# A change to a kernel

A Trainium2 kernel in raw Bass. Each change is traced through the code before it is run; then its result is given, and at the end why.

## The inputs

From the reference program:

~~~python
kernel_name = 'mk_decoder_preln_d1_seqx_r8_90b70a'
~~~

The reference program's inputs, by name, type and shape:

~~~text
x: float32 [8, 56, 128]
ctx_1024: float32 [8, 1500, 128]
L0_attn_W_kv: float32 [128, 32]
L0_attn_g_kv: float32 [32]
L0_attn_W_kdec: float32 [32, 128]
L0_attn_W_vdec: float32 [32, 128]
L0_attn_W_q: float32 [128, 64]
L0_attn_W_qdec: float32 [64, 128]
L0_attn_W_krope: float32 [128, 512]
L0_attn_W_qrope: float32 [64, 512]
L0_attn_W_o: float32 [128, 128]
L0_xattn_projection: float32 [32, 128]
L0_ffn_W_router: float32 [128, 8]
L0_ffn_W_up: float32 [8, 128, 512]
L0_ffn_W_down: float32 [8, 512, 128]
L0_ffn_W_sh_up: float32 [128, 512]
L0_ffn_W_sh_down: float32 [512, 128]
~~~

## The kernel

This version passes the check below. Parts that the changes do not touch are left out, as marked.

~~~python
from contextlib import ExitStack
import concourse.bass as bass
from concourse import mybir
import numpy as np
F32 = mybir.dt.float32
F32R = mybir.dt.float32r
U32 = mybir.dt.uint32
ALU = mybir.AluOpType
ACT = mybir.ActivationFunctionType
AX_X = mybir.AxisListType.X
B, T, D = 8, 56, 128
H, HD, RD = 16, 8, 32
KVR, QR = 32, 64
L, M = 1500, 32
E, HID = 8, 512
LN_EPS, RMS_EPS, XN_EPS, TOPK_EPS = 1e-5, 1e-6, 1e-6, 1e-6
SLOT = 64
PAIRS = B // 2
QK = HD + RD
HP = H // 2
VW = HD + 1
NT = B * T
GR = 4
CT = -(-L // 128)
GL = CT * 32
CW = D + 2
RING = 2
CHUNKS = HID // 128
NCH = (E + 1) * CHUNKS
PIECE = 6
NPC = NCH // PIECE
PPP = 2 * NPC // PAIRS
LATE = 3
LATE_AT = (3, 11, 19)
WARM = 3
WARM_KV, WARM_KT = 4, 2
WARM_RFQ, WARM_Y3, WARM_Y3T = 2, 10, 3
NEG = -3.0e38
W128 = dict(xpad=PAIRS * 128, ident=128, wkv=KVR, wq=QR, proj=M, krope=H * RD, wo=D, router=E, mask=T, cos=RD, sin=RD, iota=E)
COL = {}
for _k, _n in W128.items():
    COL[_k] = (sum(v for v in list(W128.values())[:len(COL)]), _n)
N_X = W128["xpad"]
N_A = N_X + sum(W128[k] for k in ("ident", "wkv", "wq", "proj"))
N_W = sum(W128.values())
def decoder_layer(nc, pack128, wqcat, pack32, ctx_nat, ctx_tr, w_up, w_down, share, out):
    with ExitStack() as stack:
        def sb(name, shape, dt=F32):
            return stack.enter_context(nc.sbuf_tensor(name, shape, dt))
        def sem(name):
            return stack.enter_context(nc.semaphore(name))
        pk = sb("pk", [128, N_W])
        identr = sb("identr", [128, 128], F32R)
        maskr = sb("maskr", [128, T], F32R)
        wqc = sb("wqc", [QR, H * QK])
        p32 = sb("p32", [KVR, 2 * H * HD + 1])
        ctxs = sb("ctxs", [128, 2 * CT * 2 * CW], F32R)
        craw = sb("craw", [128, RING * (GR * GL + CT * CW)])
# ... lines 59 to 73 left out
        vv = sb("vv", [128, B, HP, 2 * VW])
        rt = [sb(f"rt{i}", [128, H, RD]) for i in range(2)]
        qtok = sb("qtok", [128, H, SLOT])
        ktok = sb("ktok", [128, H, SLOT])
        qT = sb("qT", [128, HP, 128])
        kT = sb("kT", [128, HP, 128])
        sm = sb("sm", [128, 2, HP, T])
        mx = sb("mx", [128, 2, HP])
        pr = sb("pr", [128, HP, 2, SLOT])
        pT = sb("pT", [128, HP, 128])
        rs = sb("rs", [128, H])
        at = sb("at", [128, H, HD])
        atT = sb("atT", [128, 128])
        x1 = sb("x1", [128, PAIRS, 128])
        y2 = sb("y2", [128, 128])
        y2T = sb("y2T", [128, 128])
        rfq = sb("rfq", [M, 128])
        rf = sb("rf", [128, GL])
# ... lines 92 to 106 left out
        RA = stack.enter_context(nc.psum_tensor("RA", [128, 2, 512], F32))
        RB = stack.enter_context(nc.psum_tensor("RB", [128, 2, 512], F32))
        M0 = stack.enter_context(nc.psum_tensor("M0", [128, 512], F32))
        X0 = stack.enter_context(nc.psum_tensor("X0", [128, 512], F32))
        C0 = stack.enter_context(nc.psum_tensor("C0", [128, 512], F32))
        K0 = stack.enter_context(nc.psum_tensor("K0", [128, 512], F32))
        cb = craw[:, 0:E * NT].rearrange("p (e t) -> p e t", e=E)
        hf = craw[:, E * NT:(E + 4) * NT].rearrange("p (k t) -> p k t", k=4)
        hh, hl = (ctxs[:, k * 4 * NT:(k + 1) * 4 * NT].rearrange("p (k t) -> p k t", k=4) for k in range(2))
        rl = [a[:, :, :].rearrange("p h d -> p (h d)")[:, 0:NT] for a in rt]
        ot = qT[:, :, :].rearrange("p j t -> p (j t)")[:, 0:2 * NT].rearrange("p (k t) -> p k t", k=2)
        cT = kT[0:E, 0:4, :]
        acc = kT[:, 4:8, :].rearrange("p q (i t) -> p (q i) t", i=2)
        accv = acc[:, :, 0:T]
        fin = y1
        kvt, kvsq, kvn = (x1[:, k, :].rearrange("p (q d) -> p q d", q=PAIRS) for k in range(3))
        kvl, kvh = kvlh[0:M, :], kvlh[M:2 * M, :]
        ctxn = craw[:, RING * GR * GL:].rearrange("p (r d) -> p r d", r=RING)
        ctxtv = craw[:, 0:RING * GR * GL].rearrange("p (r g t) -> p r g t", r=RING, g=GR)
        ctxsv = ctxs[:, :].rearrange("p (r j k d) -> p r j k d", r=2, j=CT, k=2)
        ubank = [RA[:, 0, :], RA[:, 1, :], RB[:, 0, :], RB[:, 1, :]]
        obank = [C0[:, :], K0[:, :]]
        fbank = [a[:, 0:256].rearrange("p (q d) -> p q d", q=2) for a in (X0, M0)]
        def on_pool(c):
            return c % 8 in (1, 3, 7) and c < NCH - CHUNKS
        def low_count(c):
            return sum(on_pool(k) == on_pool(c) for k in range(c + 1))
        def wait_low(engine, c):
            engine.wait_ge(S["hlp"] if on_pool(c) else S["hlv"], low_count(c))
        def tiles(b):
            return ctxn[:, b % RING, :].rearrange("p (j d) -> p j d", j=CT)
        def col(name):
            a, n = COL[name]
            return pk[:, a:a + n]
        ident = col("ident")
        xin = col("xpad").rearrange("p (q d) -> p q d", q=PAIRS)
        s_x, s_inA, s_inB, s_out = sem("s_x"), sem("s_inA"), sem("s_inB"), sem("s_out")
        s_share = sem("s_share")
        s_cb = [sem("s_cb0"), sem("s_cb1")]
        s_cn = [sem(f"s_cn{i}") for i in range(RING)]
        s_ct = [sem(f"s_ct{i}") for i in range(RING)]
        s_w = [sem("s_w0"), sem("s_w1")]
        names = """pads ln_stat ln_mean ln_eps ln_pow y1 yT qc kvtok kvcp kvsq kvss kvms kvpow kvn kvtp kvnT v vv
            pq pk rq rk qadd kadd qtp ktp qT kT sc idm smx sub prb ptp pT pv rsum atn atp atT wo x1 y2 y2tp y2T
            rfqp rfq xo den drec x2 y3 y3tp y3T y3l cs rf rft fh rfs ch cl ck kvl kvh kvs wh wl lg en one prbs topv topx topf dsum drc selc cmb
            cmtp cT up rl h hh hlv hlp dn ot acc0 acc7 accd accp ftp fin""".split()
        S = {n: sem("s_" + n) for n in names}
        block = stack.enter_context(nc.Block())
        @block.sync
        def _(sp):
            sp.dma_start(pk[:, 0:N_X], pack128[:, 0:N_X]).then_inc(s_x, 16)
            sp.dma_start(pk[:, N_X:N_A], pack128[:, N_X:N_A]).then_inc(s_inA, 16)
            def context_t(b):
                if b >= RING:
                    sp.wait_ge(S["cs"], b - RING + 1)
                sp.dma_start(ctxtv[:, b % RING, :, :], ctx_tr[b]).then_inc(s_ct[b % RING], 16)
            def context_n(b):
                if b >= RING:
                    sp.wait_ge(S["cl"], b - RING + 1)
                sp.dma_start(ctxn[:, b % RING, :], ctx_nat[b]).then_inc(s_cn[b % RING], 16)
            def weights(k):
                if k >= 2:
                    sp.wait_ge(S["wl"], k - 1)
                src = w_up if k < NPC else w_down
                j = k % NPC
                sp.dma_start(wraw[:, k % 2, :, :], src[:, j * PIECE:(j + 1) * PIECE, :]).then_inc(s_w[k % 2], 16)
            context_t(0)
            sp.dma_start(pk[:, N_A:N_W], pack128[:, N_A:N_W]).then_inc(s_inB, 16)
            sp.dma_start(wqc[:, :], wqcat).then_inc(s_inB, 16)
            sp.dma_start(p32[:, :], pack32).then_inc(s_inB, 16)
# ... lines 177 to 196 left out
        def _(pe):
            def slots(a, b):
                return a[:, b // 2, (b % 2) * SLOT:(b % 2) * SLOT + SLOT]
            def ctx_scores(b):
                pe.wait_ge(s_ct[b % RING], 16 * (b // RING + 1))
                if b >= 1:
                    pe.wait_ge(S["rf"], b)
                for g in range(GR):
                    mm = pe.matmul(C0[M * g:M * (g + 1), 0:GL], col("proj"), ctxtv[:, b % RING, g, :], start=True, stop=True)
                mm.then_inc(S["cs"], 1)
            def ctx_sums(b, half):
                if half == 0:
                    pe.wait_ge(S["rfs"], b + 1)
                    pe.wait_ge(S["cl"], b + 1)
                    if b >= 1:
                        pe.wait_ge(S["kvs"], b)
                for j in range(half * CT // 2, (half + 1) * CT // 2):
                    mm = pe.matmul(K0[0:2 * M, 0:2 * CW], rfs[:, j, :, :].rearrange("p k m -> p (k m)"),
                                   ctxsv[:, b % 2, j, :, :].rearrange("p k d -> p (k d)"), start=(j == 0), stop=(j == CT - 1))
                if half == 1:
                    mm.then_inc(S["ck"], 1)
            def keep_warm(n):
                for _ in range(n):
                    pe.matmul(K0[:, 0:128], ident, ident, start=True, stop=True)
            def queries(p):
                if p >= 1:
                    pe.wait_ge(S["sub"], 2 * p)
                for g in range(2):
                    mm = pe.matmul(RA[:, g, 0:8 * QK], qcT[:, p, :], wqc[:, g * 8 * QK:(g + 1) * 8 * QK], start=True, stop=True)
                mm.then_inc(S["pq"], 1)
            def key_heads(g):
                return RB[:, g, 0:8 * QK].rearrange("p (h d) -> p h d", h=8)
            def queries_turned(p):
                pe.wait_ge(S["qadd"], p + 1)
                pe.wait_ge(S["rq"], 3 * (p + 1))
                for j in range(HP):
                    mm = pe.transpose(RA[:, j // 4, (j % 4) * 128:(j % 4 + 1) * 128],
                                      qtok[:, 2 * j:2 * j + 2, :].rearrange("p h d -> p (h d)"), ident)
                mm.then_inc(S["qtp"], 1)
            def rope_keys(p):
                if p >= 1:
                    pe.wait_ge(S["pT"], 2 * p)
                for g in range(2):
                    pe.matmul(key_heads(g)[:, :, HD:QK], yT[:, p, :], col("krope")[:, g * 256:(g + 1) * 256], start=True, stop=True)
            def content_keys(p):
                for g in range(2):
                    mm = pe.matmul(key_heads(g)[:, :, 0:HD], kvnT[:, p, :], p32[:, g * 64:(g + 1) * 64], start=True, stop=True)
                mm.then_inc(S["pk"], 1)
            def heads_turned(p):
                pe.wait_ge(S["atn"], p + 1)
                pe.transpose(M0[:, 144:272], at[:, :, :].rearrange("p h d -> p (h d)"), ident).then_inc(S["atp"], 1)
            def attn_out(p):
                pe.wait_ge(S["atT"], p + 1)
                pe.matmul(M0[:, 272:400], atT[:, :], col("wo"), start=True, stop=True).then_inc(S["wo"], 1)
            def y2_transpose(p):
                pe.wait_ge(S["y2"], p + 1)
                if p >= 1:
                    pe.wait_ge(S["y3T"], 2 * p)
                pe.transpose(X0[:, 0:128], y2[:, :], ident).then_inc(S["y2tp"], 1)
            def query_features(p):
                pe.wait_ge(S["y2T"], p + 1)
                pe.matmul(X0[0:M, 128:256], col("proj"), y2T[:, :], start=True, stop=True).then_inc(S["rfqp"], 1)
            def cross_out(p):
                pe.wait_ge(S["rfq"], p + 1)
                pe.wait_ge(S["kvs"], 2 * p + 2)
                for i in range(2):
                    mm = pe.matmul(X0[i * SLOT:(i + 1) * SLOT, 256:256 + D + 1], rfq[:, i * SLOT:(i + 1) * SLOT],
                                   kvs[:, 2 * p + i, :], start=True, stop=True)
                mm.then_inc(S["xo"], 1)
            def y3_transpose(p):
                pe.wait_ge(S["y3"], p + 1)
                pe.transpose(X0[:, 0:128], y3[:, :], ident).then_inc(S["y3tp"], 1)
            pe.wait_ge(S["pads"], 1)
            for _ in range(WARM):
                pe.matmul(K0[:, :], vv[:, 0:2, :, :].rearrange("p b j d -> p (b j d)")[:, 0:128],
# ... lines 272 to 281 left out
            mm.then_inc(S["kvtok"], 1)
            pe.matmul(RA[0:QR, 0, :], col("wq"), yT[:, :, :].rearrange("p q t -> p (q t)"), start=True, stop=True).then_inc(S["kvtok"], 1)
            pe.wait_ge(s_inB, 48)
            pe.wait_ge(S["kvnT"], 1)
# ... lines 286 to 288 left out
            pe.wait_ge(S["kvn"], 1)
            for p in range(PAIRS):
                mm = pe.transpose(M0[0:KVR, p * 128:(p + 1) * 128], kvn[:, p, :], ident)
            mm.then_inc(S["kvtp"], 1)
            keep_warm(WARM_KV)
            pe.wait_ge(S["kvnT"], 2)
            content_keys(0)
            queries_turned(0)
            wv = p32[:, H * HD:2 * H * HD].rearrange("p (j o d) -> p j o d", j=HP, o=2)
            for b in range(B):
                for o in range(2):
                    mm = pe.matmul(M0[64 * o:64 * o + 64, b * 64:(b + 1) * 64], slots(kvnT, b), wv[:, :, o, :],
                                   start=True, stop=True)
            mm.then_inc(S["v"], 1)
            for p in range(PAIRS):
                for j in range(HP):
                    if j % (HP // 2) == 0:
                        pe.wait_ge(S["kadd"], 2 * p + 1 + j // (HP // 2))
                    mm = pe.transpose(RB[:, j // 4, (j % 4) * 128:(j % 4 + 1) * 128],
                                      ktok[:, 2 * j:2 * j + 2, :].rearrange("p h d -> p (h d)"), ident)
                    if j % (HP // 2) == HP // 2 - 1:
                        mm.then_inc(S["ktp"], 1)
                if p >= 1:
                    heads_turned(p - 1)
                if p >= 1:
                    ctx_scores(2 * p + 1)
                    attn_out(p - 1)
                if p >= 2:
                    y3_transpose(p - 2)
                if p == 0:
                    keep_warm(WARM_KT)
                pe.wait_ge(S["qT"], p + 1)
                if p == 0:
                    pe.wait_ge(S["idm"], 2)
                for o in range(2):
                    r = slice(64 * o, 64 * o + SLOT)
                    for j in range(HP):
                        if o == 0 and j % (HP // 2) == 0:
                            pe.wait_ge(S["kT"], 2 * p + 1 + j // (HP // 2))
                        for i in range(2):
                            mm = pe.matmul(RA[i * SLOT:(i + 1) * SLOT, o, j * T:(j + 1) * T],
                                           qT[r, j, i * SLOT:(i + 1) * SLOT], kT[r, j, i * SLOT:i * SLOT + T],
                                           start=(j == 0), stop=False)
                    mm = pe.matmul(RA[:, o, 0:HP * T], identr[:, :], maskr[:, :].unsqueeze(1).broadcast_to([128, HP, T]),
                                   start=False, stop=True)
                    mm.then_inc(S["sc"], 1)
                    if o == 0:
                        ctx_sums(2 * p, 0)
# ... lines 337 to 344 left out
                if p >= 1:
                    cross_out(p - 1)
                pe.wait_ge(S["prb"], 2 * (p + 1))
                for j in range(HP):
                    mm = pe.transpose(RB[:, j // 4, (j % 4) * 128:(j % 4 + 1) * 128],
                                      pr[:, j, :, :].rearrange("p o t -> p (o t)"), ident)
                    if j % (HP // 2) == HP // 2 - 1:
                        mm.then_inc(S["ptp"], 1)
                ctx_sums(2 * p + 1, 0)
                if p < PAIRS - 1:
# ... lines 355 to 358 left out
                if p >= 1:
                    pe.wait_ge(S["x1"], p)
                for j in range(HP):
                    if j % (HP // 2) == 0:
                        pe.wait_ge(S["pT"], 2 * p + 1 + j // (HP // 2))
                    for i in range(2):
                        mm = pe.matmul(M0[i * SLOT:(i + 1) * SLOT, j * 2 * VW:(j + 1) * 2 * VW],
                                       pT[:, j, i * SLOT:(i + 1) * SLOT], vv[:, 2 * p + i, j, :], start=True, stop=True)
                mm.then_inc(S["pv"], 1)
                if p < PAIRS - 1:
                    queries_turned(p + 1)
# ... lines 370 to 374 left out
            def product_high(bank, wh, wl, xh, first):
                pe.matmul(bank, wh, xh, start=first, stop=False)
                pe.matmul(bank, wl, xh, start=False, stop=False)
            def product_low(bank, wh, xl, last):
                return pe.matmul(bank, wh, xl, start=False, stop=last)
            def tokens(a, b0, b1):
                return a.rearrange("p q (i t) -> p (q i) t", i=2)[:, b0:b1, 0:T]
            def up_high(c, b0, b1):
                if c % PIECE == 0:
                    pe.wait_ge(S["wl"], c // PIECE + 1)
                product_high(ubank[c % 4][:, b0 * T:b1 * T], wuh[:, c, :], wul[:, c, :], tokens(y3h[:, :, :], b0, b1), True)
            def up_low(c, b0, b1):
                return product_low(ubank[c % 4][:, b0 * T:b1 * T], wuh[:, c, :], tokens(y3l[:, :, :], b0, b1), True)
            def up(c):
                if c >= 4:
                    pe.wait_ge(S["h"], c - 3)
                up_high(c, 0, B)
                up_low(c, 0, B).then_inc(S["up"], 1)
            def router(p):
                return pe.matmul(M0[:, p * E:(p + 1) * E], y3T[:, p, :], col("router"), start=True, stop=True)
            def down(c):
                e, j = divmod(c, CHUNKS)
                if j == 0 and e >= 2:
                    pe.wait_ge(S["acc0"], 1) if e == 2 else pe.wait_ge(S["ot"], e - 2)
                if c % PIECE == 0:
                    pe.wait_ge(S["wl"], NPC + c // PIECE + 1)
                pe.wait_ge(S["hh"], c + 1)
                bank = obank[e % 2][:, 0:NT]
                product_high(bank, wdh[:, c, :], wdl[:, c, :], hh[:, c % 4, :], j == 0)
                wait_low(pe, c)
                product_low(bank, wdh[:, c, :], hl[:, c % 4, :], j == CHUNKS - 1).then_inc(S["dn"], 1)
            p, done = PAIRS - 1, B - 2
            for c in range(4):
                up_high(c, 0, done)
            pe.wait_ge(S["y3l"], p)
            for c in range(4):
                up_low(c, 0, done)
            y2_transpose(p)
            for q in range(p):
# ... lines 414 to 423 left out
            for c in range(4):
                up_high(c, done, B)
                if c == 0:
                    pe.wait_ge(S["y3l"], PAIRS)
                up_low(c, done, B).then_inc(S["up"], 1)
            for c in range(NCH):
                down(c)
# ... lines 431 to 433 left out
                    pe.wait_ge(S["cmb"], 1)
                    for p in range(PAIRS):
                        mm = pe.transpose(X0[0:E, p * 128:(p + 1) * 128], sel[:, 4, p, :], ident)
                    mm.then_inc(S["cmtp"], 1)
            for p in range(PAIRS):
                pe.wait_ge(S["accd"], p // 2 + 1)
                mm = pe.transpose(fbank[p // 2][:, p % 2, :], acc[:, 2 * p:2 * p + 2, :].rearrange("p b t -> p (b t)"), ident)
                mm.then_inc(S["ftp"], 1)
        @block.scalar
        def _(act):
            def copy(dst, src, after, n, done, scale=1.0):
                act.wait_ge(S[after], n)
                act.activation(dst, src, ACT.Copy, scale=scale).then_inc(S[done], 1)
            def flat(a):
                return a.rearrange("p a b -> p (a b)")
            def ctx_exp(b):
                act.wait_ge(S["cs"], b + 1)
                if b >= 1:
                    act.wait_ge(S["rft"], b)
                act.activation(rf[:, :], C0[:, 0:GL], ACT.Exp,
                               scale=float(D) ** -0.5).then_inc(S["rf"], 1)
            def ctx_low(b):
                if b >= 1:
                    act.wait_ge(S["kvs"], b)
                copy(kvl[:, :], K0[M:2 * M, 0:2 * CW], "ck", b + 1, "kvl")
            def ctx_high(b):
                act.wait_ge(s_cn[b % RING], 16 * (b // RING + 1))
                if b >= 2:
                    act.wait_ge(S["ck"], b - 1)
                act.activation(ctxsv[:, b % 2, :, 0, :], tiles(b), ACT.Copy).then_inc(S["ch"], 1)
            def weights_high(k):
                act.wait_ge(s_w[k % 2], 16 * (k // 2 + 1))
                j = k % NPC
                act.activation((wuh if k < NPC else wdh)[:, j * PIECE:(j + 1) * PIECE, :], wraw[:, k % 2, :, :],
                               ACT.Copy).then_inc(S["wh"], 1)
            def y3_copies(p):
                copy(y3T[:, p, :], X0[:, 0:128], "y3tp", p + 1, "y3T")
                copy(y3h[:, p, :], X0[:, 0:128], "y3tp", p + 1, "y3T")
            def query_exp(p):
                act.wait_ge(S["rfqp"], p + 1)
                if p >= 1:
                    act.wait_ge(S["xo"], p)
                act.activation(rfq[:, :], X0[0:M, 128:256], ACT.Exp, scale=float(D) ** -0.5).then_inc(S["rfq"], 1)
            copy(flat(yT[:, :, :]), M0[:, :], "yT", 1, "qc")
            ctx_exp(0)
            copy(flat(qcT[:, :, :]), RA[0:QR, 0, :], "kvtok", 2, "kvnT")
            act.wait_ge(s_inB, 48)
            copy(flat(kvnT[:, :, :]), M0[0:KVR, :], "kvtp", 1, "kvnT", scale=p32[:, 256:257])
            def turned_queries(p):
                if p >= 1:
                    act.wait_ge(S["sc"], 2 * p)
                copy(flat(qT[:, :, :]), flat(RA[:, :, :]), "qtp", p + 1, "qT")
            ctx_high(0)
            def half(dst, g, after, p, done):
                copy(flat(dst[:, g * HP // 2:(g + 1) * HP // 2, :]), RB[:, g, :], after, 2 * p + g + 1, done)
            def probabilities(p, o):
                if o == 0:
                    act.wait_ge(S["pads"], 2)
                    if p >= 1:
                        act.wait_ge(S["ptp"], 2 * p)
                act.wait_ge(S["sub"], 2 * p + o + 1)
                act.activation(pr[:, :, o, 0:T], sm[:, o, :, :], ACT.Exp, scale=float(QK) ** -0.5).then_inc(S["prb"], 1)
            turned_queries(0)
            for p in range(PAIRS):
                if p >= 1:
                    act.wait_ge(S["sc"], 2 * p)
                half(kT, 0, "ktp", p, "kT")
                if p >= 1:
                    copy(atT[:, :], M0[:, 144:272], "atp", p, "atT")
                half(kT, 1, "ktp", p, "kT")
                ctx_exp(2 * p + 1)
                ctx_high(2 * p + 1)
                if p < PAIRS - 1:
                    weights_high(PPP * p)
                if p >= 2:
                    y3_copies(p - 2)
                probabilities(p, 0)
                if p >= 1:
                    copy(y2T[:, :], X0[:, 0:128], "y2tp", p, "y2T")
                    query_exp(p - 1)
                ctx_low(2 * p)
                probabilities(p, 1)
                if p < PAIRS - 1:
                    weights_high(PPP * p + 1)
                if p >= 1:
                    act.wait_ge(S["pv"], p)
                half(pT, 0, "ptp", p, "pT")
                half(pT, 1, "ptp", p, "pT")
                if p < PAIRS - 1:
                    ctx_exp(2 * p + 2)
                    ctx_high(2 * p + 2)
                    turned_queries(p + 1)
                    ctx_low(2 * p + 1)
                    weights_high(PPP * p + 2)
            p = PAIRS - 1
            y3_copies(p - 1)
            copy(atT[:, :], M0[:, 144:272], "atp", p + 1, "atT")
            ctx_low(2 * p + 1)
            copy(y2T[:, :], X0[:, 0:128], "y2tp", p + 1, "y2T")
            query_exp(p)
            y3_copies(p)
            def relu(c):
                act.wait_ge(S["up"], c + 1)
                if c >= 2:
                    act.wait_ge(S["h"], c - 1)
                act.activation(rl[c % 2], ubank[c % 4][:, 0:NT], ACT.Relu).then_inc(S["rl"], 1)
            def hidden_high(c):
                act.wait_ge(S["h"], c + 1)
                if c >= 4:
                    act.wait_ge(S["dn"], c - 3)
                act.activation(hh[:, c % 4, :], hf[:, c % 4, :], ACT.Copy).then_inc(S["hh"], 1)
# ... lines 545 to 548 left out
            for c in range(1, NCH):
# ... lines 550 to 553 left out
                if c == 6:
                    copy(flat(cT[:, :, :]), X0[0:E, :], "cmtp", 1, "cT")
            hidden_high(NCH - 1)
        @block.gpsimd
        def _(pool):
            pool.memset(mhalf[:, :], -0.5)
            pool.memset(vv[:, :, :, :], 0.0).then_inc(S["pads"], 1)
            pool.memset(qtok[:, :, QK:SLOT], 0.0)
            pool.memset(ktok[:, :, QK:SLOT], 0.0)
            pool.memset(pr[:, :, :, T:SLOT], 0.0).then_inc(S["pads"], 1)
            def power(dst, src, after, n, done):
                pool.wait_ge(S[after], n)
                pool.tensor_tensor(dst, src, mhalf[:, 0:src.shape[1]], ALU.pow).then_inc(S[done], 1)
            pool.wait_ge(S["pads"], 2)
            power(rstd[:, 0, :], vpe[:, 0, :], "ln_eps", 1, "ln_pow")
            power(kvrs[:, :], kvms[:, :], "kvms", 1, "kvpow")
            def low(dst, src, high, done):
                pool.tensor_tensor(dst, src, high.bitcast(F32), ALU.subtract).then_inc(S[done], 1)
            def query_sum(p):
                pool.wait_ge(S["rq"], 3 * (p + 1))
                pool.tensor_tensor(qtok[:, :, HD:QK], rt[0][:, :, :], rt[1][:, :, :], ALU.add).then_inc(S["qadd"], 1)
            def ctx_lows(b):
                pool.wait_ge(S["ch"], b + 1)
                low(ctxsv[:, b % 2, :, 1, :], tiles(b), ctxsv[:, b % 2, :, 0, :], "cl")
            def weights_low(k):
                pool.wait_ge(S["wh"], k + 1)
                h, l = (wuh, wul) if k < NPC else (wdh, wdl)
                j = k % NPC
                low(l[:, j * PIECE:(j + 1) * PIECE, :], wraw[:, k % 2, :, :], h[:, j * PIECE:(j + 1) * PIECE, :], "wl")
            def ln_power(k, p):
                power(rstd[:, k, p:p + 1], vpe[:, k, p:p + 1], "ln_eps", 2 * p + k + 1, "ln_pow")
            query_sum(0)
            ctx_lows(0)
            for p in range(PAIRS):
                if p >= 1:
                    ln_power(1, p - 1)
                ctx_lows(2 * p + 1)
                if p < PAIRS - 1:
                    weights_low(PPP * p)
                    weights_low(PPP * p + 1)
                    query_sum(p + 1)
                if p >= 1:
                    ln_power(2, p - 1)
                if p < PAIRS - 1:
                    ctx_lows(2 * p + 2)
                    weights_low(PPP * p + 2)
            ln_power(1, PAIRS - 1)
            ln_power(2, PAIRS - 1)
            def add_expert(e):
                pool.wait_ge(S["ot"], e)
                if e == 1:
                    pool.wait_ge(S["acc0"], 1)
                else:
                    pool.wait_ge(S["accp"], e - 1)
                pool.tensor_tensor(accv, accv, ot[:, e % 2, :].rearrange("p (b t) -> p b t", b=B),
                                   ALU.add).then_inc(S["accp"], 1)
            for c in range(NCH):
                if on_pool(c):
                    pool.wait_ge(S["hh"], c + 1)
                    if c >= 4:
                        pool.wait_ge(S["dn"], c - 3)
                    low(hl[:, c % 4, :], hf[:, c % 4, :], hh[:, c % 4, :], "hlp")
                if c % CHUNKS == CHUNKS - 1 and 3 * CHUNKS - 1 <= c < NCH - 1:
# ... lines 617 to 620 left out
        def _(v):
            count = {}
            def step(ins, name):
                ins.then_inc(S[name], 1)
                count[name] = count.get(name, 0) + 1
            def own(name):
                v.wait_ge(S[name], count[name])
            def bcast(a, shape):
                return a.unsqueeze(len(a.shape)).broadcast_to(shape)
            def high(dst, src):
                return v.tensor_copy(dst, src)
            def low(dst, src, h):
                return v.tensor_tensor(dst, src, h.bitcast(F32), ALU.subtract)
            def features_turned(b):
                v.wait_ge(S["rf"], b + 1)
                if b >= 1:
                    own("rfs")
                step(v.transpose(rft[:, :, :].rearrange("p j m -> p (j m)"), rf[:, :]), "rft")
            def features_high(b):
                if b >= 1:
                    v.wait_ge(S["ck"], b)
                own("rft")
                step(high(rfs[:, :, 0, :], rft[:, :, :]), "fh")
            def features_low(b):
                own("fh")
                step(low(rfs[:, :, 1, :], rft[:, :, :], rfs[:, :, 0, :]), "rfs")
            def ctx_total_features(b):
                v.wait_ge(S["kvl"], b + 1)
                step(v.tensor_tensor(kvh[:, :], K0[0:M, 0:2 * CW], kvl[:, :], ALU.add), "kvh")
            def ctx_total(b):
                own("kvh")
                step(v.tensor_tensor(kvs[:, b, :], kvh[:, 0:D + 1], kvh[:, CW:CW + D + 1], ALU.add), "kvs")
            def y3_low(p):
                v.wait_ge(S["y3T"], 2 * p + 2)
                step(low(y3l[:, p, :], y3T[:, p, :], y3h[:, p, :]), "y3l")
            def ln_stats(x, k, p):
                step(v.bn_stats(stats[:, k, p, :], x), "ln_stat")
            def ln_mean(k, p):
                own("ln_stat")
                step(v.bn_aggr(mv[:, k, p, :], stats[:, k, p, :]), "ln_mean")
            def ln_eps(k, p0, p1):
                own("ln_mean")
                step(v.tensor_scalar(vpe[:, k, p0:p1], mv[:, k, p0:p1, 1], LN_EPS, None, ALU.add), "ln_eps")
            def ln_apply(dst, x, k, p):
                return v.tensor_scalar(dst, x, mv[:, k, p, 0:1], rstd[:, k, p:p + 1], ALU.subtract, ALU.mult)
            v.wait_ge(s_x, 16)
            for p in range(PAIRS):
# ... lines 668 to 674 left out
            v.wait_ge(s_inA, 16)
            step(high(identr[:, :], ident), "idm")
            v.wait_ge(S["kvtok"], 1)
            step(v.tensor_copy(kvt[:, :, :].rearrange("p a b -> p (a b)"), X0[:, 0:PAIRS * KVR]), "kvcp")
            own("kvcp")
            step(v.tensor_tensor(kvsq[:, :, :], kvt[:, :, :], kvt[:, :, :], ALU.mult), "kvsq")
            own("kvsq")
            step(v.tensor_reduce(kvss[:, :], kvsq[:, :, :], AX_X, ALU.add), "kvss")
            own("kvss")
            step(v.tensor_scalar(kvms[:, :], kvss[:, :], 1.0 / KVR, RMS_EPS, ALU.mult, ALU.add), "kvms")
            v.wait_ge(S["kvpow"], 1)
            step(v.tensor_tensor(kvn[:, :, :], kvt[:, :, :], bcast(kvrs[:, :], [128, PAIRS, KVR]), ALU.mult), "kvn")
            v.wait_ge(S["pads"], 2)
            v.memset(vv[0:64, :, :, HD:HD + 1], 1.0)
            v.memset(vv[64:128, :, :, VW + HD:VW + HD + 1], 1.0)
            def heads(region):
                return region[:, :, 0:8 * QK].rearrange("p g (h d) -> p g h d", h=8)
            c4 = [128, 2, 8, RD]
            half = [128, 2, 8, RD // 2]
            cosed, sined = (a[:, :, :].rearrange("p (g h) d -> p g h d", g=2) for a in rt)
            def table(name, a, b, shape):
                return col(name)[:, a:b].unsqueeze(1).unsqueeze(1).broadcast_to(shape)
            def times_cos(region):
                v.tensor_tensor(cosed, heads(region)[:, :, :, HD:QK], table("cos", 0, RD, c4), ALU.mult)
            def times_sin(region, k, done):
                a, b = (0, 16) if k == 0 else (16, 0)
                step(v.tensor_tensor(sined[:, :, :, a:a + 16], heads(region)[:, :, :, HD + b:HD + b + 16],
                                     table("sin", a, a + 16, half), ALU.mult), done)
            def content(region, tok, done):
                th = tok[:, :, :].rearrange("p (g h) d -> p g h d", g=2)
                step(v.tensor_copy(th[:, :, :, 0:HD], heads(region)[:, :, :, 0:HD]), done)
            def attn_sums(p):
                v.wait_ge(S["pv"], p + 1)
                step(v.reciprocal(rs[:, :], M0[:, 0:HP * 2 * VW].rearrange("p (h d) -> p h d", h=H)[:, :, HD]), "rsum")
            def attn_norm(p):
                own("rsum")
                if p >= 1:
                    v.wait_ge(S["atp"], p)
                step(v.tensor_tensor(at[:, :, :], M0[:, 0:HP * 2 * VW].rearrange("p (h d) -> p h d", h=H)[:, :, 0:HD],
                                     bcast(rs[:, :], [128, H, HD]), ALU.mult), "atn")
            def residual1(p):
                v.wait_ge(S["wo"], p + 1)
                step(v.tensor_tensor(x1[:, p, :], M0[:, 272:400], xin[:, p, :], ALU.add), "x1")
            def stats1(p):
                own("x1")
                ln_stats(x1[:, p, :], 1, p)
            def norm2(p):
                v.wait_ge(S["ln_pow"], 2 * p + 2)
                if p >= 1:
                    v.wait_ge(S["y2tp"], p)
                step(ln_apply(y2[:, :], x1[:, p, :], 1, p), "y2")
            def cross_sums(p):
                v.wait_ge(S["xo"], p + 1)
                step(v.tensor_scalar(den[:, 0:1], X0[:, 256 + D:257 + D], XN_EPS * float(M) ** 0.5, None, ALU.add), "den")
            def cross_recip():
                own("den")
                step(v.reciprocal(den[:, 1:2], den[:, 0:1]), "drec")
            def residual2(p):
                own("drec")
                step(v.scalar_tensor_tensor(out=x2[:, p, :], in0=X0[:, 256:256 + D], scalar=den[:, 1:2], in1=x1[:, p, :],
                                            op0=ALU.mult, op1=ALU.add), "x2")
            def stats2(p):
                own("x2")
                ln_stats(x2[:, p, :], 2, p)
            def norm3(p):
                v.wait_ge(S["ln_pow"], 2 * p + 3)
                if p >= 1:
                    v.wait_ge(S["y3tp"], p)
                step(ln_apply(y3[:, :], x2[:, p, :], 2, p), "y3")
            v.wait_ge(s_inB, 48)
            step(high(maskr[:, :], col("mask")), "idm")
            v.wait_ge(S["pq"], 1)
            times_cos(RA)
            times_sin(RA, 0, "rq")
            times_sin(RA, 1, "rq")
            content(RA, qtok, "rq")
            for p in range(PAIRS):
                v.wait_ge(S["qadd"], p + 1)
                if p >= 1:
                    v.wait_ge(S["ktp"], 2 * p)
                v.wait_ge(S["pk"], p + 1)
                times_cos(RB)
                if p >= 2:
                    norm3(p - 2)
                times_sin(RB, 0, "rk")
                if p >= 1:
                    attn_sums(p - 1)
                times_sin(RB, 1, "rk")
                if p >= 1:
                    attn_norm(p - 1)
                content(RB, ktok, "rk")
                own("rk")
                for g in range(2):
                    heads_g = slice(g * H // 2, (g + 1) * H // 2)
                    step(v.tensor_tensor(ktok[:, heads_g, HD:QK], rt[0][:, heads_g, :], rt[1][:, heads_g, :], ALU.add), "kadd")
                if p >= 1:
                    ctx_total_features(2 * p - 1)
                features_turned(2 * p)
                if p >= 1:
                    ctx_total(2 * p - 1)
                features_high(2 * p)
                features_low(2 * p)
                if p == 0:
                    v.wait_ge(S["v"], 1)
                    for o in range(2):
                        src = M0[64 * o:64 * o + 64, :].rearrange("p (b j d) -> p b j d", b=B, j=HP)
                        ins = v.tensor_copy(vv[64 * o:64 * o + 64, :, :, o * VW:o * VW + HD], src)
                    step(ins, "vv")
                if p >= 1:
# ... lines 784 to 787 left out
                if p >= 1:
                    v.wait_ge(S["prb"], 2 * p)
                wide = [128, HP, T]
                for o in range(2):
                    v.wait_ge(S["sc"], 2 * p + o + 1)
                    scores = RA[:, o, 0:HP * T].rearrange("p (j t) -> p j t", j=HP)
                    step(v.tensor_reduce(mx[:, o, :], scores, AX_X, ALU.max), "smx")
                    own("smx")
                    step(v.tensor_tensor(sm[:, o, :, :], scores, bcast(mx[:, o, :], wide), ALU.subtract), "sub")
                    if o == 0 and p >= 1:
                        norm2(p - 1)
                features_turned(2 * p + 1)
                ctx_total_features(2 * p)
                features_high(2 * p + 1)
                ctx_total(2 * p)
                features_low(2 * p + 1)
                if p < PAIRS - 1:
                    v.wait_ge(S["pq"], p + 2)
                    v.wait_ge(S["qtp"], p + 1)
                    own("kadd")
                    times_cos(RA)
                if p >= 1:
                    cross_sums(p - 1)
                if p < PAIRS - 1:
                    times_sin(RA, 0, "rq")
                if p >= 1:
                    cross_recip()
                if p < PAIRS - 1:
                    times_sin(RA, 1, "rq")
                if p >= 1:
                    residual2(p - 1)
                if p < PAIRS - 1:
                    content(RA, qtok, "rq")
                if p >= 1:
                    stats2(p - 1)
                if p >= 2:
                    y3_low(p - 2)
                if p >= 1:
                    ln_mean(2, p - 1)
                    ln_eps(2, p - 1, p)
            p = PAIRS - 1
            norm3(p - 1)
            attn_sums(p)
            attn_norm(p)
            residual1(p)
            stats1(p)
            ln_mean(1, p)
            ln_eps(1, p, p + 1)
            y3_low(p - 1)
            norm2(p)
            ctx_total_features(2 * p + 1)
# ... lines 839 to 847 left out
            def hidden(c):
                v.wait_ge(S["rl"], c + 1)
                if c >= 4:
                    v.wait_ge(S["hh"], c - 3)
                    wait_low(v, c - 4)
                step(v.scalar_tensor_tensor(out=hf[:, c % 4, :], in0=ubank[c % 4][:, 0:NT], scalar=0.0, in1=rl[c % 2],
                                            op0=ALU.max, op1=ALU.mult), "h")
            def hidden_low(c):
                if on_pool(c):
                    return
                v.wait_ge(S["hh"], c + 1)
                if c >= 4:
                    v.wait_ge(S["dn"], c - 3)
                step(low(hl[:, c % 4, :], hf[:, c % 4, :], hh[:, c % 4, :]), "hlv")
            def tok(a):
                return a.rearrange("p (b t) -> p b t", b=B)
            def expert_out(e):
                v.wait_ge(S["dn"], CHUNKS * (e + 1))
                if e == 0:
                    step(v.tensor_copy(accv, tok(obank[0][:, 0:NT])), "acc0")
                    return
                v.wait_ge(s_cb[e > 2], 16 * (2 if e <= 2 else E - 2))
# ... lines 870 to 874 left out
                for k in range(2):
                    t = slice(k * NT // 2, (k + 1) * NT // 2)
                    half = accv[:, k * B // 2:(k + 1) * B // 2, :]
                    step(v.tensor_tensor(ot[:, e % 2, t], obank[e % 2][:, t], cb[:, e - 1, t], ALU.mult), "ot")
                    own("ot")
                    step(v.tensor_tensor(half, half, ot[:, e % 2, t].rearrange("p (b t) -> p b t", b=B // 2), ALU.add), "accd")
            shape = [128, PAIRS, E]
            def choose_probs():
                v.memset(acc[:, :, T:SLOT], 0.0)
                v.wait_ge(S["en"], 1)
                step(v.tensor_scalar(gate[:, 1, :, :], gate[:, 0, :, :], 1.0, None, ALU.add), "one")
                own("one")
                step(v.reciprocal(gate[:, 2, :, :], gate[:, 1, :, :]), "prbs")
            def choose_top():
                own("prbs")
                for p in range(PAIRS):
                    step(v.max(top[:, p, :], gate[:, 2, p, :]), "topv")
                own("topv")
                for p in range(PAIRS):
                    step(v.max_index(topi[:, p, :], top[:, p, :], gate[:, 2, p, :]), "topx")
            def choose_share():
                own("topx")
                step(v.tensor_copy(topf[:, :, :], topi[:, :, 0:2]), "topf")
                step(v.tensor_tensor(tden[:, 0, :], top[:, :, 0], top[:, :, 1], ALU.add), "dsum")
                own("dsum")
                step(v.tensor_scalar(tden[:, 1, :], tden[:, 0, :], TOPK_EPS, None, ALU.add), "dsum")
                own("dsum")
                step(v.reciprocal(tden[:, 2, :], tden[:, 1, :]), "drc")
                own("topf")
                iota = col("iota").unsqueeze(1).broadcast_to(shape)
                for k in range(2):
                    step(v.tensor_tensor(sel[:, k, :, :], iota, bcast(topf[:, :, k], shape), ALU.is_equal), "selc")
            def choose_weights():
                own("selc")
                for k in range(2):
                    step(v.tensor_tensor(sel[:, 2 + k, :, :], sel[:, k, :, :], bcast(top[:, :, k], shape), ALU.mult), "selc")
                own("selc")
                step(v.tensor_tensor(sel[:, 0, :, :], sel[:, 2, :, :], sel[:, 3, :, :], ALU.add), "selc")
                own("selc")
                own("drc")
                step(v.tensor_tensor(sel[:, 4, :, :], sel[:, 0, :, :], bcast(tden[:, 2, :], shape), ALU.mult), "cmb")
# ... lines 916 to 933 left out
def _constants():
    mask = np.zeros((2, SLOT, T), np.float32)
    mask[:, :T] = np.where(np.tril(np.ones((T, T), bool)), 0.0, NEG)
    inv_freq = 1.0 / 10000.0 ** (np.arange(0, RD, 2, dtype=np.float32) / RD)
    freqs = np.outer(np.arange(T, dtype=np.float32), inv_freq)
    cos, sin = np.zeros((2, SLOT, RD), np.float32), np.zeros((2, SLOT, RD), np.float32)
    cos[:, :T] = np.cos(np.concatenate([freqs, freqs], -1))
    sin[:, :T] = np.sin(np.concatenate([-freqs, freqs], -1))
    return {
        "ident": np.eye(128, dtype=np.float32), "mask": mask.reshape(128, T), "cos": cos.reshape(128, RD),
        "sin": sin.reshape(128, RD), "iota": np.tile(np.arange(E, dtype=np.float32), (128, 1)),
    }
def kernel(x, ctx_1024, L0_attn_W_kv, L0_attn_g_kv, L0_attn_W_kdec, L0_attn_W_vdec, L0_attn_W_q, L0_attn_W_qdec,
# ... lines 947 to 974 left out
    args = [nc.dram_tensor(k, v.shape, mybir.dt.from_np(v.dtype), kind="ExternalInput").ap() for k, v in arrays.items()]
    out = nc.dram_tensor("out", (128, PAIRS, D), F32, kind="ExternalOutput").ap()
    share = nc.dram_tensor("share", (E, B, T), F32, kind="Internal").ap()
# ... lines 978 to 981 left out
~~~

## The check

Each version is built for the chip and then run in the instruction-level simulator with its race detector on. The run must end, and the outputs must be finite and agree with the reference within bounds. A version can fail by a data race, a semaphore race, a deadlock, NaN or inf, wrong values, a read of memory that it has not written, or a refusal by the build. The simulator fills memory that was never written with NaN and refuses most reads of bytes that still belong to an earlier tile.

## Change 1, to the kernel above

~~~diff
--- before.py
+++ after.py
@@ -147,7 +147,7 @@
         s_ct = [sem(f"s_ct{i}") for i in range(RING)]
         s_w = [sem("s_w0"), sem("s_w1")]
         names = """pads ln_stat ln_mean ln_eps ln_pow y1 yT qc kvtok kvcp kvsq kvss kvms kvpow kvn kvtp kvnT v vv
-            pq pk rq rk qadd kadd qtp ktp qT kT sc idm smx sub prb ptp pT pv rsum atn atp atT wo x1 y2 y2tp y2T
+            pq pk rq rk qcont kcont qadd kadd qtp ktp qT kT sc idm smx sub prb ptp pT pv rsum atn atp atT wo x1 y2 y2tp y2T
             rfqp rfq xo den drec x2 y3 y3tp y3T y3l cs rf rft fh rfs ch cl ck kvl kvh kvs wh wl lg en one prbs topv topx topf dsum drc selc cmb
             cmtp cT up rl h hh hlv hlp dn ot acc0 acc7 accd accp ftp fin""".split()
         S = {n: sem("s_" + n) for n in names}
@@ -228,7 +228,8 @@
                 return RB[:, g, 0:8 * QK].rearrange("p (h d) -> p h d", h=8)
             def queries_turned(p):
                 pe.wait_ge(S["qadd"], p + 1)
-                pe.wait_ge(S["rq"], 3 * (p + 1))
+                pe.wait_ge(S["rq"], 2 * (p + 1))
+                pe.wait_ge(S["qcont"], p + 1)
                 for j in range(HP):
                     mm = pe.transpose(RA[:, j // 4, (j % 4) * 128:(j % 4 + 1) * 128],
                                       qtok[:, 2 * j:2 * j + 2, :].rearrange("p h d -> p (h d)"), ident)
@@ -301,6 +302,7 @@
                                    start=True, stop=True)
             mm.then_inc(S["v"], 1)
             for p in range(PAIRS):
+                pe.wait_ge(S["kcont"], p + 1)
                 for j in range(HP):
                     if j % (HP // 2) == 0:
                         pe.wait_ge(S["kadd"], 2 * p + 1 + j // (HP // 2))
@@ -446,6 +448,9 @@
                 act.activation(dst, src, ACT.Copy, scale=scale).then_inc(S[done], 1)
             def flat(a):
                 return a.rearrange("p a b -> p (a b)")
+            def content(dst, region, after, p, done):
+                copy(dst[:, :, 0:HD].rearrange("p (g h) d -> p g h d", g=2),
+                     region[:, :, 0:8 * QK].rearrange("p g (h d) -> p g h d", h=8)[:, :, :, 0:HD], after, p + 1, done)
             def ctx_exp(b):
                 act.wait_ge(S["cs"], b + 1)
                 if b >= 1:
@@ -477,6 +482,7 @@
             copy(flat(yT[:, :, :]), M0[:, :], "yT", 1, "qc")
             ctx_exp(0)
             copy(flat(qcT[:, :, :]), RA[0:QR, 0, :], "kvtok", 2, "kvnT")
+            content(qtok, RA, "pq", 0, "qcont")
             act.wait_ge(s_inB, 48)
             copy(flat(kvnT[:, :, :]), M0[0:KVR, :], "kvtp", 1, "kvnT", scale=p32[:, 256:257])
             def turned_queries(p):
@@ -493,13 +499,14 @@
                         act.wait_ge(S["ptp"], 2 * p)
                 act.wait_ge(S["sub"], 2 * p + o + 1)
                 act.activation(pr[:, :, o, 0:T], sm[:, o, :, :], ACT.Exp, scale=float(QK) ** -0.5).then_inc(S["prb"], 1)
+            content(ktok, RB, "pk", 0, "kcont")
             turned_queries(0)
             for p in range(PAIRS):
                 if p >= 1:
                     act.wait_ge(S["sc"], 2 * p)
+                if p >= 1:
+                    copy(atT[:, :], M0[:, 144:272], "atp", p, "atT")
                 half(kT, 0, "ktp", p, "kT")
-                if p >= 1:
-                    copy(atT[:, :], M0[:, 144:272], "atp", p, "atT")
                 half(kT, 1, "ktp", p, "kT")
                 ctx_exp(2 * p + 1)
                 ctx_high(2 * p + 1)
@@ -515,6 +522,9 @@
                 probabilities(p, 1)
                 if p < PAIRS - 1:
                     weights_high(PPP * p + 1)
+                if p < PAIRS - 1:
+                    act.wait_ge(S["qtp"], p + 1)
+                    content(qtok, RA, "pq", p + 1, "qcont")
                 if p >= 1:
                     act.wait_ge(S["pv"], p)
                 half(pT, 0, "ptp", p, "pT")
@@ -522,6 +532,8 @@
                 if p < PAIRS - 1:
                     ctx_exp(2 * p + 2)
                     ctx_high(2 * p + 2)
+                    act.wait_ge(S["ktp"], 2 * p + 2)
+                    content(ktok, RB, "pk", p + 1, "kcont")
                     turned_queries(p + 1)
                     ctx_low(2 * p + 1)
                     weights_high(PPP * p + 2)
@@ -570,7 +582,9 @@
             def low(dst, src, high, done):
                 pool.tensor_tensor(dst, src, high.bitcast(F32), ALU.subtract).then_inc(S[done], 1)
             def query_sum(p):
-                pool.wait_ge(S["rq"], 3 * (p + 1))
+                pool.wait_ge(S["rq"], 2 * (p + 1))
+                if p >= 1:
+                    pool.wait_ge(S["qtp"], p)
                 pool.tensor_tensor(qtok[:, :, HD:QK], rt[0][:, :, :], rt[1][:, :, :], ALU.add).then_inc(S["qadd"], 1)
             def ctx_lows(b):
                 pool.wait_ge(S["ch"], b + 1)
@@ -700,9 +714,6 @@
                 a, b = (0, 16) if k == 0 else (16, 0)
                 step(v.tensor_tensor(sined[:, :, :, a:a + 16], heads(region)[:, :, :, HD + b:HD + b + 16],
                                      table("sin", a, a + 16, half), ALU.mult), done)
-            def content(region, tok, done):
-                th = tok[:, :, :].rearrange("p (g h) d -> p g h d", g=2)
-                step(v.tensor_copy(th[:, :, :, 0:HD], heads(region)[:, :, :, 0:HD]), done)
             def attn_sums(p):
                 v.wait_ge(S["pv"], p + 1)
                 step(v.reciprocal(rs[:, :], M0[:, 0:HP * 2 * VW].rearrange("p (h d) -> p h d", h=H)[:, :, HD]), "rsum")
@@ -747,7 +758,6 @@
             times_cos(RA)
             times_sin(RA, 0, "rq")
             times_sin(RA, 1, "rq")
-            content(RA, qtok, "rq")
             for p in range(PAIRS):
                 v.wait_ge(S["qadd"], p + 1)
                 if p >= 1:
@@ -762,7 +772,6 @@
                 times_sin(RB, 1, "rk")
                 if p >= 1:
                     attn_norm(p - 1)
-                content(RB, ktok, "rk")
                 own("rk")
                 for g in range(2):
                     heads_g = slice(g * H // 2, (g + 1) * H // 2)
@@ -803,7 +812,6 @@
                 features_low(2 * p + 1)
                 if p < PAIRS - 1:
                     v.wait_ge(S["pq"], p + 2)
-                    v.wait_ge(S["qtp"], p + 1)
                     own("kadd")
                     times_cos(RA)
                 if p >= 1:
@@ -816,8 +824,6 @@
                     times_sin(RA, 1, "rq")
                 if p >= 1:
                     residual2(p - 1)
-                if p < PAIRS - 1:
-                    content(RA, qtok, "rq")
                 if p >= 1:
                     stats2(p - 1)
                 if p >= 2:
~~~

### Trace

1. The hunks, in order.
- Names: semaphores `qcont`, `kcont`.
- PE `queries_turned`: `rq` target 3(p+1) becomes 2(p+1), plus `qcont` p+1.
- PE pair loop: `kcont` p+1 ahead of the key transposes into RB.
- ACT: new `content`, a Copy from RA or RB (two banks each) to columns 0:8 of `qtok` or `ktok`.
- ACT prologue: `content(qtok, RA, "pq", 0, ...)`, and `content(ktok, RB, "pk", 0, ...)` before `turned_queries(0)`.
- ACT loop: the `atT` copy moves ahead of `half(kT, 0, ...)`; query content goes before the `pT` copies, key content before `turned_queries(p + 1)`.
- Pool `query_sum`: `rq` 2(p+1), and `qtp` p for p >= 1.
- Vector: `content` and its three calls go, with `v.wait_ge(S["qtp"], p + 1)`.

2. Counts. Vector now steps `rq` twice per pair, in the two `times_sin` calls: 2, 4, 6, 8. PE and Pool wait for 2, 4, 6, 8. `rk` is waited on only through `own("rk")`, which counts its own steps. `qcont` and `kcont` each get one ACT increment per pair, four in all, against targets 1 to 4. One engine increments each, so no target can be met by a different increment.

3. Operand shapes. The destination is `qtok[:, :, 0:8]` as [128, 2, 8, 8]; the source is [128, 2, 8, 8] with steps 512, 40, 1. That is the partition dim and three free dims, within the 4-D layout the Trainium skill gives for an operand (SBUF page). ScalarE may read PSUM and write SBUF. The Copy is fp32 to fp32. Shapes agree.

4. `qtok` writers and readers. Is there a write over a tile still being transposed? For p=0, ACT writes columns 0:8 after `pq` 1, Pool writes 8:40 after `rq` 2, and Pool's pads 40:64 came before that on its queue and ahead of its own `pads` 2 wait. PE reads after `qadd` 1, `rq` 2 and `qcont` 1, so every byte is written. For trip p=1, ACT runs `act.wait_ge(S["qtp"], p + 1)`, value 2, before content for pair 2; that is the completion of `queries_turned(1)`. Pool's `query_sum(2)` waits `qtp` 2. At the last use, pair 3, both wait for 3. Both writers carry the WAR wait that Vector dropped.

5. Does Vector still need `qtp`? After the removal `times_cos(RA)` waits `pq` p+2 and its own `kadd`, and it writes `rt[0]`, not `qtok`. Readers of `rt` are `query_sum(p)`, covered by `v.wait_ge(S["qadd"], p + 1)` at the top of the trip, and the `kadd` sums, covered by `own("kadd")`. The RA bytes it reads come from `queries(p+1)`, which `pq` reports. Nothing is lost.

6. `ktok`. For p=0, content waits `pk` 1; PE waits `kcont` 1 and then `kadd` 1, 2. For later pairs, `act.wait_ge(S["ktp"], 2 * p + 2)` covers both halves of pair p before columns 0:8 change. Vector's columns 8:40 keep `ktp` 2p. The pads were reported by `pads` 2, which Vector waited for earlier, ahead of `kadd`. Closed.

7. Overwriting PSUM under the new reads. `queries_turned(p)` overwrites RA after both `rq` and `qcont`. Key transposes overwrite RB after `kcont` and `kadd`, the latter behind `own("rk")`. `times_cos` has no increment, but it precedes `times_sin` on Vector's strict FIFO, and `rq`/`rk` are reported by the later instructions. No PE write meets the new reads.

8. ACT content and Vector `times_cos`/`times_sin` now read the same RA and RB banks after the same `pq` or `pk`, with no order between the two engines. The Trainium skill (PSUM page) says a ScalarE read against a VectorE read in one bank and quadrant raises a collision on the chip. These are two reads, so no byte changes and a race over data does not arise. Whether the detector models read against read is not shown. This stays a real risk.

9. Deadlock at startup. The `qcT` copy gives `kvnT` 1, PE can go on to the queries, `pq` 1 releases content. The `kvnT` copy then gives 2, PE runs `content_keys(0)`, `pk` 1 releases key content. `queries_turned(0)` needs Vector, Pool and `qcont`, all available; `kcont` 1 comes before `turned_queries(0)`. No cycle.

10. Deadlock in trip p=1. `atT` first: PE finishes key transposes, then `heads_turned(0)` after `atn` 1; Vector issues `attn_norm(0)` before `kadd`. None of that needs `kT` of this trip, so the move is safe. Next, ACT waits `pq` 3 before `half(pT, 0, ...)`. `queries(2)` waits `sub` 4 only. Even if PE runs `cross_out(0)`, transposes after `prb` 4, and `ctx_sums(3, 0)` needing `rfs` 4, `cl` 4, `kvs` 3 ahead of it, `ctx_exp(3)`, `ctx_high(3)`, `ctx_low(2)` and `prb` 4 are all earlier on ACT. If the call sits in left-out lines 355 to 358, it must stand before `rope_keys(2)`, which waits `pT` 4. That order is not printed. `rope_keys` first would lock ACT on `pq` and PE on `pT`.

11. Later in the trip, key content waits `pk` 3. `pT` 4 was issued earlier on ACT, so `rope_keys(2)` can run; `queries_turned(2)` needs `qcont` 3, also earlier. `turned_queries(2)` follows, and PE needs `qT` 3 only after `kcont` 3. `ctx_low(3)` still follows, and Vector wants `kvl` 4 only after trip 2's `kadd`, which needs no later ACT work. In trip p=3 ACT's content calls and their waits are skipped, and `atT` of pair 3 is copied in the tail.

12. Weighing. Byte orders, counts and start values close. The riskiest new access is ACT's content write to `qtok`, closed by `act.wait_ge(S["qtp"], p + 1)`. Two doubts remain: unordered ACT and Vector reads of one PSUM bank (B if the detector counts them), and the unseen order of `queries(p+1)` against `rope_keys(p+1)` (D). Neither is established by the printed lines; the forecast is a pass.

Verdict before the run: it passes the check (chance of passing: 66 in 100).

### Result

The version failed with a data race.

~~~text
PsumBankConflict: PSUM bank conflict (core 0): Activation READ(RA) and the earlier DVE READ(RA) both use PSUM bank 0, partitions 0-31, and nothing orders them: the earlier instruction is DVE instruction #25 and engine Activation is only synchronized with DVE instructions through #13.
Prior Instruction I-1791 : DVE TensorTensor out=[dt.float32@rt1_set+16:[[512, 128], [32, 16], [1, 16]]] in=[dt.float32@RA_set+8:[[1024, 128], [512, 2], [40, 8], [1, 16]], dt.float32@pk_set+1520:[[1544, 128], [0, 2], [0, 8], [1, 16]]] op=AluOpType.mult  update:S[s_rq]++1
Current Instruction I-1175 : ACT Activation wait:S[s_pq]>=1 out=[dt.float32@qtok_set:[[1024, 128], [64, 16], [1, 8]]] in=[dt.float32@RA_set:[[1024, 128], [512, 2], [40, 8], [1, 8]], 0, 1, 0] func=ActivationFunctionType.Copy  update:S[s_qcont]++1
~~~

## Trying a fix

Step 8 found this fault. The DVE read is the second `times_sin(RA, 1, "rq")` (RA+8, rt1+16, DVE #25); ACT's `content` waits only `s_pq` >= 1, knowing DVE through #13. `content` must follow both `times_sin` reads: `rq` for RA, and likewise `rk` for RB, at 2(p+1).

~~~diff
--- before.py
+++ after.py
@@ -451,5 +451,5 @@
             def content(dst, region, after, p, done):
                 copy(dst[:, :, 0:HD].rearrange("p (g h) d -> p g h d", g=2),
-                     region[:, :, 0:8 * QK].rearrange("p g (h d) -> p g h d", h=8)[:, :, :, 0:HD], after, p + 1, done)
+                     region[:, :, 0:8 * QK].rearrange("p g (h d) -> p g h d", h=8)[:, :, :, 0:HD], after, 2 * (p + 1), done)
             def ctx_exp(b):
                 act.wait_ge(S["cs"], b + 1)
@@ -483,5 +483,5 @@
             ctx_exp(0)
             copy(flat(qcT[:, :, :]), RA[0:QR, 0, :], "kvtok", 2, "kvnT")
-            content(qtok, RA, "pq", 0, "qcont")
+            content(qtok, RA, "rq", 0, "qcont")
             act.wait_ge(s_inB, 48)
             copy(flat(kvnT[:, :, :]), M0[0:KVR, :], "kvtp", 1, "kvnT", scale=p32[:, 256:257])
@@ -500,5 +500,5 @@
                 act.wait_ge(S["sub"], 2 * p + o + 1)
                 act.activation(pr[:, :, o, 0:T], sm[:, o, :, :], ACT.Exp, scale=float(QK) ** -0.5).then_inc(S["prb"], 1)
-            content(ktok, RB, "pk", 0, "kcont")
+            content(ktok, RB, "rk", 0, "kcont")
             turned_queries(0)
             for p in range(PAIRS):
@@ -525,5 +525,5 @@
                 if p < PAIRS - 1:
                     act.wait_ge(S["qtp"], p + 1)
-                    content(qtok, RA, "pq", p + 1, "qcont")
+                    content(qtok, RA, "rq", p + 1, "qcont")
                 if p >= 1:
                     act.wait_ge(S["pv"], p)
@@ -534,5 +534,5 @@
                     ctx_high(2 * p + 2)
                     act.wait_ge(S["ktp"], 2 * p + 2)
-                    content(ktok, RB, "pk", p + 1, "kcont")
+                    content(ktok, RB, "rk", p + 1, "kcont")
                     turned_queries(p + 1)
                     ctx_low(2 * p + 1)
~~~

Each content copy now follows the last Vector read of its region, and PE still waits for `qcont` or `kcont` before overwriting. Targets 2, 4, 6, 8 match two steps per pair. The new waits reach further into Vector's queue: `cross_sums` needs `xo`, `norm3` needs `ln_pow`, `attn_sums` needs `pv`; their ACT inputs are issued earlier. Unprinted PE order around `rope_keys` remains a deadlock risk, but a pass is likelier. Chance of passing: 83 in 100.

The patched version passed the check.

The pass confirms that the missing order was the fault, and that waiting on Vector in ACT's loop closes no deadlock with the left-out `rope_keys` order as it stands; the patched version was not run on a chip. It cures the fault, keeps `content` on ACT, and gives up its overlap with Vector's rotary reads of the same products. The RB hunks are not proven alone.

## Why change 1 failed

Two engines may not use one PSUM bank and quadrant at once, even for two reads; the rule is the Trainium skill's (PSUM page). Before the change Vector's own queue kept `content` behind both `times_sin` reads. On a chip, overlapping ScalarE and VectorE reads raise `PSUM_COLLISION`, status 1004, and readers mostly get wrong data. Both engines were released by the same matmul count, so the reads could overlap.

The trace in hindsight. Step 8 found the exact pair and called it a risk, but gave a false reason to discount it: "These are two reads, so no byte changes and a race over data does not arise." The page it cites says that colliding readers mostly get wrong data. The stated check does not say whether read against read counts, so that doubt was fair, but inferring from two reads that no byte changes was not. Step 12 then ranked this certain lack of order beside an unseen line and forecast a pass. It also called ACT's write to `qtok` the riskiest new access, when that was ACT's read of RA.

Step 10's doubt, an ACT wait ahead of the `pT` copies, is settled by the run: the patched version still waits there, for `rq`, which itself needs `pq`, and it ends.

To carry over. When a change moves a PSUM access from one engine to another, check that it is ordered against every other engine's accesses to the same bank and quadrant, reads against reads included. A shared wait on the producing matmul orders each after PE but not the two against each other.
